# A change to a kernel

A Trainium2 kernel in raw Bass. Each change is traced through the code before it is run; then its result is given, and at the end why.

## The inputs

From the reference program:

~~~python
kernel_name = 'mk_perceiver_d1_seqx_r2_0d6eca'
~~~

The reference program's inputs, by name, type and shape:

~~~text
x: float32 [1, 256, 512]
ctx_1024: float32 [1, 25088, 512]
L0_xattn_Wq: float32 [512, 512]
L0_xattn_bq: float32 [512]
L0_xattn_Wk: float32 [512, 512]
L0_xattn_bk: float32 [512]
L0_xattn_Wv: float32 [512, 512]
L0_xattn_bv: float32 [512]
L0_attn_w_in: float32 [1536, 512]
L0_attn_kernel_offsets: float32 [16, 16]
L0_attn_kernel_amplitudes: float32 [16, 16]
L0_attn_kernel_sharpness: float32 [16, 16]
L0_ffn_Wg: float32 [512, 8]
L0_ffn_W1: float32 [8, 512, 1024]
L0_ffn_W2: float32 [8, 512, 1024]
L0_ffn_W3: float32 [8, 1024, 512]
~~~

## The kernel

This version passes the check below. Parts that the changes do not touch are left out, as marked.

~~~python
from contextlib import ExitStack
import concourse.bass as bass
from concourse import mybir
ALU = mybir.AluOpType
ACT = mybir.ActivationFunctionType
F16 = mybir.dt.float16
F32 = mybir.dt.float32
I32 = mybir.dt.int32
AX = mybir.AxisListType.X
P = 128
D = 512
DT = D // P
T = 256
S = 25088
CH = 512
NCH = S // CH
HC = CH // 2
NB = 8
DK = 64
# ... lines 20 to 27 stand in the diff
K2 = 16
E = 8
HID = 1024
PIECE = 256
NPC = HID // PIECE
NJ = E * NPC
FW_SCALE = 32.0
HH_SCALE = 64.0
def exists(c, n, count=NCH):
    return not isinstance(c, int) or 0 <= c + n < count
def after(c, n, least=0):
    return not isinstance(c, int) or c + n >= least
def back(c, u, lag, per=NB):
    return (c, u - lag) if u >= lag else (c - 1, u - lag + per)
def layer(nc, x, ctxt, wq, bq, wk, bk, wv, bv, w_in, offs, amps, shrp, wg, w1, w2, w3, out):
# ... lines 43 to 55 stand in the diff
        stream = sb("stream", [P, 2, D], F32)
        bn6 = sb("bn6", [P, 2, 6], F32)
        mv = sb("mv", [P, 2, 2], F32)
        rstd = sb("rstd", [P, 2], F32)
        bvb = sb("bvb", [P, D], F32)
        bq_sb = sb("bq_sb", [P, DT], F32)
# ... lines 62 to 64 left out
        l_acc = sb("l_acc", [P, 2 * NB], F32)
        nmax = [sb(f"nmax{i}", [P, 2 * NB], F32) for i in range(2)]
        lsum = [sb(f"lsum{i}", [P, 2 * NB], F32) for i in range(2)]
# ... lines 68 to 74 stand in the diff
        cross = ExitStack()
        ctx_f = [sb(f"ctx_f{i}", [P, DT, CH], F32, cross) for i in range(2)]
        ctx_s = [[sb(f"ctx_s{i}{k}", [P, DT, CH], F16, cross) for k in range(2)] for i in range(2)]
        wk_s = [sb(f"wk_s{k}", [P, DT, D], F16, cross) for k in range(2)]
# ... lines 79 to 101 stand in the diff
        gate = sb("gate", [P, 12, 2, E], F32)
        gone = sb("gone", [P, 8, 2], F32)
        comb = sb("comb", [P, 2 * E], F32)
        x_s = [sb(f"x_s{k}", [P, DT, T], F16) for k in range(2)]
        wst = sb("wst", [P, 4, 3, 1024], F32)
        wsp = [sb(f"wsp{k}", [P, 2, 3, 1024], F16) for k in range(2)]
# ... lines 108 to 115 stand in the diff
        pool_step, ident_ready, sel_ready = sem("pool_step"), sem("ident_ready"), sem("sel_ready")
        dve_step, act_step = sem("dve_step"), sem("act_step")
        rel_ready, tisa_arg, tisa_exp = sem("rel_ready"), sem("tisa_arg"), sem("tisa_exp")
        tisa_summed, tisa_out = sem("tisa_summed"), sem("tisa_out")
        var_ready, root_done = sem("var_ready"), sem("root_done")
        ln_done, ln_turned, xT_ready = sem("ln_done"), sem("ln_turned"), sem("xT_ready")
        q_done, q_ready, w_high, w_split = sem("q_done"), sem("q_ready"), sem("w_high"), sem("w_split")
        state_ready = sem("state_ready")
# ... lines 124 to 149 stand in the diff
            step(1)
            with eng.Fori(2, E - 1, 1) as r:
                step(r)
            step(E - 1)
# ... lines 154 to 184 stand in the diff
                    src = w[j] if isinstance(j, int) else w[bass.ds(j, 1)].rearrange("a p c -> p (a c)")
                    sp.dma_start(wst[:, i, n, :], src).then_inc(piece_loaded[i], 16)
            for i in range(4):
                load_piece(i, i)
            with sp.Fori(4, NJ - 3, 4) as j:
                for i in range(4):
                    sp.wait_ge(piece_low, 3 * (j + (i - 3)))
                    load_piece(j + i, i)
            sp.wait_ge(combined, 2 * E)
            sp.dma_start(out.rearrange("a (t r) d -> t (a r) d", r=2), stream[:, :, :]).then_inc(out_stored, 16)
            sp.wait_ge(out_stored, 16)
        @block.gpsimd
        def _(pool):
            pool.dma_start(bq_sb[:, :], bq).then_inc(small_loaded, 16)
            pool.dma_start(bk_sb[:, :], bk).then_inc(small_loaded, 16)
            pool.dma_start(bvb[:, :], bv.partition_broadcast(P)).then_inc(small_loaded, 16)
            pool.dma_start(tsm[:, 0, :], offs).then_inc(small_loaded, 16)
            pool.dma_start(tsm[:, 1, :], amps).then_inc(small_loaded, 16)
            pool.dma_start(tsm[:, 2, :], shrp).then_inc(small_loaded, 16)
            pool.memset(ident[:, :], 0.0).then_inc(pool_step, 1)
            pool.memset(tsel[:, :, :], 1.0).then_inc(pool_step, 1)
# ... lines 206 to 224 left out
            def rescale(c, half, odd):
# ... lines 226 to 233 left out
                pool.tensor_tensor(out=l_acc[:, cols], in0=l_acc[:, cols], in1=alpha[:, cols],
                                   op=ALU.mult).then_inc(l_step, 1)
# ... lines 236 to 238 left out
                pool.tensor_tensor(out=l_acc[:, cols], in0=l_acc[:, cols], in1=lsum[odd][:, cols],
                                   op=ALU.add).then_inc(scaled, 1)
            def step(c, odd):
                for u in range(NB):
                    if exists(c, 2) and u % 2 == 0:
                        k = c + 2
                        ctx_lows(k, odd, (u // 2,))
                    if exists(c, -1) and u == 1:
                        rescale(c - 1, 1, 1 - odd)
                    if exists(c, 0) and u == 5:
                        rescale(c, 0, odd)
# ... lines 250 to 252 left out
        def _(act):
            def root(i):
# ... lines 255 to 263 stand in the diff
                        act.wait_ge(ctx_loaded[odd], 8 * k + (16 - 8 * odd))
# ... lines 265 to 271 stand in the diff
                                   bias=bk_s[64:128, g:g + 1]).then_inc(proj_high, 1)
                else:
                    act.activation(v_s[odd][0][:, g - 4, :], ps, ACT.Copy).then_inc(proj_high, 1)
            def alphas(c, half):
# ... lines 276 to 278 left out
                if after(c, -1):
                    act.wait_ge(scaled, n - 1)
                act.activation(alpha[:, cols], dmax[:, cols], ACT.Exp).then_inc(alpha_done, 1)
            def step(c, odd):
                for u in range(NB):
# ... lines 284 to 294 stand in the diff
                            act.wait_ge(scaled, 2 * (c - 2) + u // 4 + 1)
                        for r in range(2):
                            col = 2 * u + r
                            ins = act.activation(prob[:, u % 4, r * HC:(r + 1) * HC], ps_s[:, u % 2, r * HC:(r + 1) * HC],
                                                 ACT.Exp, bias=nmax[odd][:, col:col + 1], scale=LOGIT_SCALE,
                                                 accum_out=lsum[odd][:, col:col + 1])
                        ins.then_inc(exp_done, 1)
                    if exists(c, 2) and u % 2 == 0:
                        k = c + 2
                        ctx_highs(k, odd, (u // 2,))
                    if exists(c, -1) and u == 0:
# ... lines 306 to 327 stand in the diff
                    act.wait_ge(t2_done, h - 1)
                for r in range(2):
                    ins = act.activation(prob2[:, h % 2, r * T:(r + 1) * T], logit[:, h % 2, r * T:(r + 1) * T], ACT.Exp,
                                         bias=nmax2[:, h % 2, r:r + 1], accum_out=lsum2[:, r, h:h + 1])
# ... lines 332 to 336 left out
            def piece_highs(j, i, parts):
                for n in parts:
# ... lines 339 to 342 left out
                    act.activation(wsp[0][:, i % 2, n, :], wst[:, i, n, :], ACT.Copy, scale=FW_SCALE).then_inc(piece_high, 1)
            piece_highs(0, 0, range(3))
            act.wait_ge(xT_ready, 6)
            act.activation(x_s[0][:, :, :], xnT[:, :, :], ACT.Copy).then_inc(x_high, 1)
            act.wait_ge(gate_diff, 1)
            act.activation(gone[:, 5, :], gone[:, 4, :], ACT.Exp).then_inc(gate_exp, 1)
            def expert(e):
                for u in range(8):
                    if exists(e, 0, E):
# ... lines 352 to 355 left out
                        act.activation(act_sb[:, u % 2, :], ps_proj[:, u % 2, 0:T], ACT.Silu,
                                       scale=1.0 / FW_SCALE).then_inc(silu_done, 1)
# ... lines 358 to 366 left out
        def _(dve):
            chain, roots = [0], [0]
            def link(ins):
                chain[0] += 1
                ins.then_inc(dve_step, 1)
                dve.wait_ge(dve_step, chain[0])
            def layernorm(src):
                for r in range(2):
                    ins = dve.bn_stats(bn6[:, r, :], src[:, r, :])
                link(ins)
                for r in range(2):
                    ins = dve.bn_aggr(mv[:, r, :], bn6[:, r, :])
                link(ins)
                dve.tensor_scalar(rstd[:, :], mv[:, :, 1], EPS, None, ALU.add).then_inc(var_ready, 1)
                roots[0] += 1
                dve.wait_ge(root_done, roots[0])
                link(dve.reciprocal(rstd[:, :], rstd[:, :]))
                for r in range(2):
                    ins = dve.tensor_scalar(xn[:, r, :], src[:, r, :], mv[:, r, 0:1], rstd[:, r:r + 1],
                                            ALU.subtract, ALU.mult)
                ins.then_inc(ln_done, 1)
            def turned(i):
# ... lines 389 to 410 stand in the diff
            dve.wait_ge(sel_ready, 1)
# ... lines 412 to 438 stand in the diff
                        dve.wait_ge(s_done, NB * c + u + 1)
                        dve.tensor_reduce(cmax[:, u % 4, :], ps_s[:, u % 2, :].rearrange("p (r k) -> p r k", r=2), AX,
# ... lines 441 to 446 left out
                        dve.scalar_tensor_tensor(out=nmax[odd][:, 2 * u:2 * u + 2], in0=cmax[:, u % 4, :], scalar=-LOGIT_SCALE,
                                                 in1=nmax[1 - odd][:, 2 * u:2 * u + 2], op0=ALU.mult,
                                                 op1=ALU.min).then_inc(nmax_done, 1)
# ... lines 450 to 456 stand in the diff
                                ins = dve.scalar_tensor_tensor(out=k_s[po][z0:z1, 2 * g + b, :], in0=ps[a0:a1, :],
                                                               scalar=bk_s[a0:a1, g:g + 1], in1=k_s[po][a0:a1, 2 * g + b, :],
                                                               op0=ALU.add, op1=ALU.subtract)
# ... lines 460 to 470 stand in the diff
                            n = 2 * dc + half
                            dve.wait_ge(nmax_done, NB * dc + 4 * half + 4)
                            if after(dc, -1):
# ... lines 474 to 485 stand in the diff
            link(dve.reciprocal(l_acc[:, :], l_acc[:, :]))
            acc3 = o_acc[:, :, :, :].rearrange("p u r d -> p (u r) d")
            link(dve.tensor_tensor(acc3, acc3, l_acc[:, :].unsqueeze(2).to_broadcast([P, 2 * NB, DK]), ALU.mult))
            for r in range(2):
                ins = dve.scalar_tensor_tensor(out=stream[:, r, :].rearrange("p (u d) -> p u d", u=NB),
                                               in0=o_acc[:, :, r, :], scalar=1.0 / (P_SCALE * W_SCALE),
                                               in1=xb[:, r, :].rearrange("p (u d) -> p u d", u=NB), op0=ALU.mult, op1=ALU.add)
# ... lines 493 to 501 stand in the diff
                if h >= 2:
                    dve.wait_ge(exp2_done, h - 1)
# ... lines 504 to 513 stand in the diff
            for r in range(2):
                ins = dve.tensor_tensor(xn[:, r, :].rearrange("p (h d) -> p h d", h=H2),
# ... lines 516 to 522 stand in the diff
                for n in parts:
                    dve.wait_ge(piece_high, 3 * j + n + 1)
                    dve.scalar_tensor_tensor(out=wsp[1][:, i % 2, n, :], in0=wst[:, i, n, :], scalar=FW_SCALE,
                                             in1=wsp[0][:, i % 2, n, :], op0=ALU.mult, op1=ALU.subtract).then_inc(piece_low, 1)
            piece_lows(0, 0, range(3))
            dve.wait_ge(x_high, 1)
            dve.tensor_tensor(x_s[1][:, :, :], xnT[:, :, :], x_s[0][:, :, :], ALU.subtract).then_inc(x_split, 1)
# ... lines 530 to 558 left out
            def expert(e):
                for u in range(8):
                    if exists(e, 0, E):
# ... lines 562 to 565 left out
                        dve.scalar_tensor_tensor(out=hh[:, u % 2, :], in0=ps_proj[:, u % 2, T:2 * T], scalar=HH_SCALE / FW_SCALE,
                                                 in1=act_sb[:, u % 2, :], op0=ALU.mult, op1=ALU.mult).then_inc(hh_done, 1)
# ... lines 568 to 571 left out
                        dve.tensor_tensor(hh_s[1][:, u % 4, :], hh[:, u % 2, :], hh_s[0][:, u % 4, :],
                                          ALU.subtract).then_inc(hh_low, 1)
                        if exists(j, 0, NJ):
                            piece_lows(j, i, (2,) if u % 2 == 1 else ())
                    if u == 1 and exists(e, -1, E):
                        dve.wait_ge(y_done, 8 * e)
                        for r in range(2):
                            if after(e, -2):
                                dve.wait_ge(combined, 2 * (e - 2) + r + 1)
                            col = e + (E * r - 1)
                            wt = comb[:, col:col + 1] if isinstance(e, int) else comb[:, bass.ds(col, 1)]
                            dve.scalar_tensor_tensor(out=stream[:, r, :], in0=ps_o[:, r, :], scalar=wt, in1=stream[:, r, :],
                                                     op0=ALU.mult, op1=ALU.add).then_inc(combined, 1)
            expert_steps(dve, expert)
        @block.tensor
        def _(pe):
            THREE = ((0, 0), (1, 0), (0, 1))
            def turn(i):
# ... lines 590 to 620 stand in the diff
                            for part in range(2):
# ... lines 622 to 654 stand in the diff
                            pe.wait_ge(added, 2 * vc + vu // 4 - 1)
                        for r in range(2):
                            col = (vu % 4) * 2 * DK + r * DK
# ... lines 658 to 713 stand in the diff
                                    start=(t == 0), stop=(t == DT - 1))
            ins.then_inc(gate_done, 1)
            pe.wait_ge(x_split, 1)
            def expert(e):
                for u in range(8):
                    if exists(e, 0, E):
# ... lines 720 to 724 left out
                        for m in range(2):
                            for t in range(DT):
                                for k, (a, b) in enumerate(THREE):
                                    col = t * PIECE + (u % 2) * P
# ... lines 729 to 777 left out
~~~

## The check

Each version is built for the chip and then run in the instruction-level simulator with its race detector on. The run must end, and the outputs must be finite and agree with the reference within bounds. A version can fail by a data race, a semaphore race, a deadlock, NaN or inf, wrong values, a read of memory that it has not written, or a refusal by the build. The simulator fills memory that was never written with NaN and refuses most reads of bytes that still belong to an earlier tile.

## Change 1, to the kernel above

~~~diff
--- before.py
+++ after.py
@@ -20,8 +20,11 @@
 W_SCALE = 16.0
 Q_SCALE = 4.0
 P_SCALE = 4096.0
+A_SCALE = 16.0
 LOGIT_SCALE = 1.0 / (W_SCALE * Q_SCALE * DK ** 0.5)
 N_START = 1e30
+TURN_LAG = 2
+PV_LAG = 5
 EPS = 1e-5
 H2 = 16
 HD = D // H2
@@ -43,13 +46,12 @@
     with ExitStack() as ctx:
         def sb(name, shape, dt, stack=ctx):
             return stack.enter_context(nc.sbuf_tensor(name, shape, dt))
-        def psum(name):
-            return ctx.enter_context(nc.psum_tensor(name, [P, 2, 512], F32))
+        def psum(name, banks):
+            return ctx.enter_context(nc.psum_tensor(name, [P, banks, 512], F32))
         def sem(name):
             return ctx.enter_context(nc.semaphore(name))
         tisa_dram = nc.dram_tensor("tisa_scores", (H2, 2, T), F32, kind="Internal")
         ident = sb("ident", [P, P], F32)
-        x_sb = sb("x_sb", [P, 2, D], F32)
         xb = sb("xb", [P, 2, D], F32)
         xn = sb("xn", [P, 2, D], F32)
         xnT = sb("xnT", [P, DT, T], F32)
@@ -68,7 +70,7 @@
         dmax = sb("dmax", [P, 2 * NB], F32)
         alpha = sb("alpha", [P, 2 * NB], F32)
         cmax = sb("cmax", [P, 4, 2], F32)
-        tisa = sb("tisa", [P, H2, 3, P], F32)
+        w_in_sb = sb("w_in_sb", [P, DT, 3 * D], F32)
         tsm = sb("tsm", [P, 3, 2], F32)
         nabs = sb("nabs", [P, 2], F32)
         tsel = sb("tsel", [P, 2, H2], F32)
@@ -79,23 +81,25 @@
         wv_s = [sb(f"wv_s{k}", [P, DT, D], F16, cross) for k in range(2)]
         q_s = [sb(f"q_s{k}", [P, NB, T], F16, cross) for k in range(2)]
         prob = sb("prob", [P, 4, 2 * HC], F32, cross)
-        pt_s = [sb(f"pt_s{k}", [P, 4, 512], F16, cross) for k in range(2)]
+        p_s = sb("p_s", [P, 4, 2, 2 * HC], F16, cross)
+        pt_s = sb("pt_s", [P, NB, 2, 4, P], F16, cross)
         setup = ExitStack()
         w_f = [sb(f"w_f{i}", [P, DT, D], F32, setup) for i in range(3)]
         q_f = sb("q_f", [P, DT, T], F32, setup)
+        tisa_e = sb("tisa_e", [P, 2, 2 * T], F32, setup)
         rel = sb("rel", [P, 2 * T], F32, setup)
         reli = sb("reli", [P, 2 * T], I32, setup)
         setup.close()
         k_s = [sb(f"k_s{i}", [P, NB, CH], F16, cross) for i in range(2)]
         v_s = [[sb(f"v_s{i}{k}", [P, 4, D], F16, cross) for k in range(2)] for i in range(2)]
         cross.close()
-        w_in_sb = sb("w_in_sb", [P, DT, 3 * D], F32)
-        kT = sb("kT", [P, DT, T], F32)
-        qT = sb("qT", [P, DT, T], F32)
-        v2 = sb("v2", [P, 2, D], F32)
+        tisa = sb("tisa", [P, H2, 3, P], F32)
+        kT_s = [sb(f"kT_s{k}", [P, DT * T], F16) for k in range(2)]
+        qT_s = [sb(f"qT_s{k}", [P, DT * T], F16) for k in range(2)]
+        v2_s = [sb(f"v2_s{k}", [P, 2 * D], F16) for k in range(2)]
         logit = sb("logit", [P, 2, 2 * T], F32)
         prob2 = sb("prob2", [P, 2, 2 * T], F32)
-        pT2 = sb("pT2", [P, 2, 512], F32)
+        pT2_s = [sb(f"pT2_s{k}", [P, 2, 512], F16) for k in range(2)]
         nmax2 = sb("nmax2", [P, 2, 2], F32)
         lsum2 = sb("lsum2", [P, 2, H2], F32)
         wg_sb = sb("wg_sb", [P, DT, E], F32)
@@ -108,8 +112,11 @@
         act_sb = sb("act_sb", [P, 2, T], F32)
         hh = sb("hh", [P, 2, T], F32)
         hh_s = [sb(f"hh_s{k}", [P, 4, T], F16) for k in range(2)]
-        ps_proj, ps_s, ps_t, ps_o = psum("ps_proj"), psum("ps_s"), psum("ps_t"), psum("ps_o")
-        x_loaded, w_loaded, small_loaded = sem("x_loaded"), sem("w_loaded"), sem("small_loaded")
+        ps_proj, ps_s, ps_o = psum("ps_proj", 4), psum("ps_s", 2), psum("ps_o", 2)
+        turned_p = [sem(f"turned_p{u}") for u in range(NB)]
+        may_turn = sem("may_turn")
+        wk_loaded, wv_loaded = sem("wk_loaded"), sem("wv_loaded")
+        x_loaded, wq_loaded, small_loaded = sem("x_loaded"), sem("wq_loaded"), sem("small_loaded")
         ctx_loaded = [sem("ctx_loaded0"), sem("ctx_loaded1")]
         tisa_stored, tisa_loaded, w_in_loaded = sem("tisa_stored"), sem("tisa_loaded"), sem("w_in_loaded")
         piece_loaded, out_stored = [sem(f"piece_loaded{i}") for i in range(4)], sem("out_stored")
@@ -124,26 +131,29 @@
         ctx_high, ctx_low = sem("ctx_high"), sem("ctx_low")
         proj_done, proj_high, proj_low = sem("proj_done"), sem("proj_high"), sem("proj_low")
         s_done, cmax_done, nmax_done, exp_done = sem("s_done"), sem("cmax_done"), sem("nmax_done"), sem("exp_done")
-        t_done, pt_high, pt_low, pv_done = sem("t_done"), sem("pt_high"), sem("pt_low"), sem("pv_done")
+        p_high, p_low, pv_done = sem("p_high"), sem("p_low"), sem("pv_done")
         dmax_done, alpha_done, scaled, added = sem("dmax_done"), sem("alpha_done"), sem("scaled"), sem("added")
         l_step = sem("l_step")
         stream_ready = sem("stream_ready")
-        qkv_done, k2_ready, q2_ready, v2_ready = sem("qkv_done"), sem("k2_ready"), sem("q2_ready"), sem("v2_ready")
+        qkv_done, qkv_high, qkv_low = sem("qkv_done"), sem("qkv_high"), sem("qkv_low")
         s2_done, logit_done, nmax2_done, exp2_done = sem("s2_done"), sem("logit_done"), sem("nmax2_done"), sem("exp2_done")
-        t2_done, pt2_ready, pv2_done = sem("t2_done"), sem("pt2_ready"), sem("pv2_done")
+        t2_done, pt2_high, pt2_low, pv2_done = sem("t2_done"), sem("pt2_high"), sem("pt2_low"), sem("pv2_done")
         gate_done, gate_diff, gate_exp, x_high, x_split = sem("gate_done"), sem("gate_diff"), sem("gate_exp"), sem("x_high"), sem("x_split")
         piece_high, piece_low = sem("piece_high"), sem("piece_low")
         hg_done, silu_done, hh_done, hh_high, hh_low = sem("hg_done"), sem("silu_done"), sem("hh_done"), sem("hh_high"), sem("hh_low")
         y_done, combined = sem("y_done"), sem("combined")
+        LOOP_END = NCH - 5
         CROSS_PV = NB * NCH
+        KQV = ((kT_s, ps_proj[:, 0:2, :].rearrange("p b c -> p (b c)")), (qT_s, ps_proj[:, 2:4, :].rearrange("p b c -> p (b c)")),
+               (v2_s, ps_o[:, :, :].rearrange("p b c -> p (b c)")))
         block = ctx.enter_context(nc.Block())
         def cross_steps(eng, step):
             for c in (-1, 0, 1):
                 step(c, c % 2)
-            with eng.Fori(2, NCH - 3, 2) as r:
+            with eng.Fori(2, LOOP_END - 1, 2) as r:
                 step(r, 0)
                 step(r + 1, 1)
-            for c in range(NCH - 3, NCH + 1):
+            for c in range(LOOP_END, NCH + 1):
                 step(c, c % 2)
         def expert_steps(eng, step):
             step(0)
@@ -154,31 +164,33 @@
             step(E)
         @block.sync
         def _(sp):
-            sp.dma_start(x_sb[:, :, :], x.rearrange("a (t r) d -> t (a r) d", r=2)).then_inc(x_loaded, 16)
-            sp.dma_start(w_f[0][:, :, :], wq).then_inc(w_loaded, 16)
-            sp.dma_start(w_f[1][:, :, :], wk).then_inc(w_loaded, 16)
-            sp.dma_start(ctx_f[0][:, :, :], ctxt[0]).then_inc(ctx_loaded[0], 16)
-            sp.dma_start(w_f[2][:, :, :], wv).then_inc(w_loaded, 16)
-            sp.dma_start(ctx_f[1][:, :, :], ctxt[1]).then_inc(ctx_loaded[1], 16)
+            def load_chunk(k, odd):
+                src = ctxt[k] if isinstance(k, int) else ctxt[bass.ds(k, 1)].rearrange("a p t c -> p (a t) c")
+                sp.dma_start(ctx_f[odd][:, :, :], src).then_inc(ctx_loaded[odd], 16)
+            sp.dma_start(stream[:, :, :], x.rearrange("a (t r) d -> t (a r) d", r=2)).then_inc(x_loaded, 16)
+            sp.dma_start(w_f[1][:, :, :], wk).then_inc(wk_loaded, 16)
+            load_chunk(0, 0)
+            sp.dma_start(w_f[2][:, :, :], wv).then_inc(wv_loaded, 16)
+            sp.dma_start(w_f[0][:, :, :], wq).then_inc(wq_loaded, 16)
+            load_chunk(1, 1)
+            sp.wait_ge(ctx_low, DT)
+            load_chunk(2, 0)
+            sp.dma_start(w_in_sb[:, :, :], w_in).then_inc(w_in_loaded, 16)
             sp.wait_ge(tisa_out, 1)
             sp.dma_start(tisa_dram.ap().rearrange("h o m -> h (o m)"), reli[0:H2, :].bitcast(F32)).then_inc(tisa_stored, 16)
-            def load_chunk(k, odd):
-                sp.wait_ge(ctx_high, DT * (k - 1))
-                sp.wait_ge(ctx_low, DT * (k - 1))
-                sp.dma_start(ctx_f[odd][:, :, :], ctxt[bass.ds(k, 1)].rearrange("a p t c -> p (a t) c")
-                             if not isinstance(k, int) else ctxt[k]).then_inc(ctx_loaded[odd], 16)
-            with sp.Fori(2, NCH - 1, 2) as k:
-                load_chunk(k, 0)
-                load_chunk(k + 1, 1)
-            load_chunk(NCH - 1, (NCH - 1) % 2)
+            def step(c, odd):
+                if exists(c, 4):
+                    sp.wait_ge(ctx_high, DT * (c + 3))
+                    sp.wait_ge(ctx_low, DT * (c + 3))
+                    load_chunk(c + 4, odd)
+            cross_steps(sp, step)
+            sp.wait_ge(pv_done, CROSS_PV)
+            sp.wait_ge(scaled, 2 * NCH)
+            sp.wait_ge(added, 2 * NCH)
             sp.wait_ge(tisa_stored, 16)
             for i, (odd, m) in enumerate(((0, 0), (1, 0), (0, 1))):
                 diagonal = bass.AP(tisa_dram, odd * T + m, [[1, P], [2 * T, H2], [1, P]])
                 sp.dma_start(tisa[:, :, i, :], diagonal).then_inc(tisa_loaded, 16)
-            sp.wait_ge(pv_done, CROSS_PV)
-            sp.wait_ge(scaled, 2 * NCH)
-            sp.wait_ge(added, 2 * NCH)
-            sp.dma_start(w_in_sb[:, :, :], w_in).then_inc(w_in_loaded, 16)
             sp.dma_start(wg_sb[:, :, :], wg).then_inc(w_in_loaded, 16)
             def load_piece(j, i):
                 for n, w in enumerate((w1, w2, w3)):
@@ -255,9 +267,6 @@
                 act.wait_ge(var_ready, i + 1)
                 act.activation(rstd[:, :], rstd[:, :], ACT.Sqrt).then_inc(root_done, 1)
             root(0)
-            for i, w_s in ((1, wk_s), (2, wv_s)):
-                act.wait_ge(w_loaded, 48)
-                act.activation(w_s[0][:, :, :], w_f[i][:, :, :], ACT.Copy, scale=W_SCALE).then_inc(w_high, 1)
             def ctx_highs(k, odd, pieces):
                 for t in pieces:
                     if t == 0:
@@ -265,7 +274,7 @@
                     act.activation(ctx_s[odd][0][:, t, :], ctx_f[odd][:, t, :], ACT.Copy).then_inc(ctx_high, 1)
             def proj_highs(c, g, odd):
                 act.wait_ge(proj_done, NB * c + g + 1)
-                ps = ps_proj[:, g % 2, :]
+                ps = ps_proj[:, g % 4, :]
                 if g < 4:
                     act.activation(k_s[odd][0:64, 2 * g, :], ps[0:64, :], ACT.Identity, bias=bk_s[0:64, g:g + 1])
                     act.activation(k_s[odd][64:128, 2 * g + 1, :], ps[64:128, :], ACT.Identity,
@@ -284,11 +293,21 @@
                     pc, pg = (c, NB - 1) if u == 0 else (c + 1, u - 1)
                     if exists(pc, 0):
                         proj_highs(pc, pg, odd if u == 0 else 1 - odd)
-                    tc, tu = back(c, u, 3)
+                    tc, tu = back(c, u, TURN_LAG)
                     if exists(tc, 0):
-                        act.wait_ge(t_done, NB * tc + tu + 1)
-                        act.activation(pt_s[0][:, tu % 4, :], ps_t[:, tu % 2, :], ACT.Copy,
-                                       scale=P_SCALE).then_inc(pt_high, 1)
+                        act.wait_ge(p_low, NB * tc + tu + 1)
+                        if after(tc, -1):
+                            act.wait_ge(pv_done, NB * (tc - 1) + tu + 1)
+                        act.sem_inc(may_turn, 1)
+                        act.dma_start_transpose(pt_s[:, tu, :, :, :].rearrange("p k b q -> p (k b) q"),
+                                                p_s[:, tu % 4, :, :].rearrange("p k c -> p (k c)")).then_inc(turned_p[tu], 16)
+                    tc, tu = back(c, u, 1)
+                    if exists(tc, 0):
+                        act.wait_ge(exp_done, NB * tc + tu + 1)
+                        fc, fu = back(c, u, 5)
+                        if exists(fc, 0):
+                            act.wait_ge(turned_p[fu], 16 * fc + 16)
+                        act.activation(p_s[:, tu % 4, 0, :], prob[:, tu % 4, :], ACT.Copy, scale=P_SCALE).then_inc(p_high, 1)
                     if exists(c, 0):
                         act.wait_ge(nmax_done, NB * c + u + 1)
                         if u % 4 == 0 and after(c, -2):
@@ -306,22 +325,24 @@
                         alphas(c - 1, 1)
                     if exists(c, 0) and u == 4:
                         alphas(c, 0)
+            act.wait_ge(wk_loaded, 16)
+            act.activation(wk_s[0][:, :, :], w_f[1][:, :, :], ACT.Copy, scale=W_SCALE).then_inc(w_high, 1)
             ctx_highs(0, 0, range(DT))
             for g in range(2):
                 act.wait_ge(tisa_arg, g + 1)
-                act.activation(q_f[:, 2 * g:2 * g + 2, :], q_f[:, 2 * g:2 * g + 2, :], ACT.Exp).then_inc(tisa_exp, 1)
+                act.activation(tisa_e[:, g, :], tisa_e[:, g, :], ACT.Exp).then_inc(tisa_exp, 1)
+            act.wait_ge(wv_loaded, 16)
+            act.activation(wv_s[0][:, :, :], w_f[2][:, :, :], ACT.Copy, scale=W_SCALE).then_inc(w_high, 1)
             cross_steps(act, step)
             root(1)
-            act.wait_ge(qkv_done, 1)
-            act.activation(kT[:, :, :].rearrange("p t c -> p (t c)"),
-                           ps_proj[:, :, :].rearrange("p b c -> p (b c)"), ACT.Copy).then_inc(k2_ready, 1)
-            act.wait_ge(qkv_done, 3)
-            act.activation(v2[:, :, :], ps_o[:, :, :], ACT.Copy).then_inc(v2_ready, 1)
+            for i, (parts, ps) in enumerate(KQV):
+                act.wait_ge(qkv_done, i + 1)
+                act.activation(parts[0][:, :], ps, ACT.Copy, scale=A_SCALE).then_inc(qkv_high, 1)
             def copy_turned(h):
                 act.wait_ge(t2_done, h + 1)
                 if h >= 2:
                     act.wait_ge(pv2_done, h - 1)
-                act.activation(pT2[:, h % 2, :], ps_t[:, h % 2, :], ACT.Copy).then_inc(pt2_ready, 1)
+                act.activation(pT2_s[0][:, h % 2, :], ps_proj[:, 2 + h % 2, :], ACT.Copy, scale=P_SCALE).then_inc(pt2_high, 1)
             for h in range(H2):
                 act.wait_ge(nmax2_done, h + 1)
                 if h >= 2:
@@ -389,22 +410,26 @@
                 for r in range(2):
                     dve.wait_ge(ln_turned, 2 * i + r + 1)
                     dve.tensor_copy(xnT[:, :, r * P:(r + 1) * P],
-                                    ps_t[:, r, :].rearrange("p (t c) -> p t c", t=DT)).then_inc(xT_ready, 1)
+                                    ps_s[:, r, :].rearrange("p (t c) -> p t c", t=DT)).then_inc(xT_ready, 1)
             dve.memset(nmax[1][:, :], N_START)
             dve.memset(o_acc[:, :, :, :], 0.0)
             link(dve.memset(l_acc[:, :], 0.0))
             dve.wait_ge(x_loaded, 16)
-            layernorm(x_sb)
+            layernorm(stream)
+            dve.wait_ge(w_high, 1)
+            dve.scalar_tensor_tensor(out=wk_s[1][:, :, :], in0=w_f[1][:, :, :], scalar=W_SCALE, in1=wk_s[0][:, :, :],
+                                     op0=ALU.mult, op1=ALU.subtract).then_inc(w_split, 1)
+            turned(0)
             dve.wait_ge(small_loaded, 96)
             dve.tensor_scalar(bk_s[:, :], bk_sb[:, :], W_SCALE, None, ALU.mult)
             for r in range(2):
-                ins = dve.tensor_tensor(xb[:, r, :], x_sb[:, r, :], bvb[:, :], ALU.add)
+                ins = dve.tensor_tensor(xb[:, r, :], stream[:, r, :], bvb[:, :], ALU.add)
             ins.then_inc(state_ready, 1)
             dve.wait_ge(rel_ready, 1)
             dve.scalar_tensor_tensor(out=nabs[:, :], in0=tsm[:, 2, :], scalar=-1.0, in1=tsm[:, 2, :], op0=ALU.mult, op1=ALU.min)
             link(dve.tensor_copy(rel[:, :], reli[:, :]))
             for g in range(2):
-                d = q_f[:, 2 * g:2 * g + 2, :].rearrange("p a b -> p (a b)")
+                d = tisa_e[:, g, :]
                 link(dve.tensor_scalar(d, rel[:, :], tsm[:, 0, g:g + 1], None, ALU.subtract))
                 dve.scalar_tensor_tensor(out=d, in0=d, scalar=nabs[:, g:g + 1], in1=d, op0=ALU.mult,
                                          op1=ALU.mult).then_inc(tisa_arg, 1)
@@ -412,27 +437,27 @@
             for g in range(2):
                 ins = dve.tensor_scalar(tsel[:, g, :], tsel[:, g, :], tsm[:, 1, g:g + 1], None, ALU.mult)
             ins.then_inc(sel_ready, 1)
-            turned(0)
-            for i, w_s in ((1, wk_s), (2, wv_s)):
-                dve.wait_ge(w_high, i)
-                dve.scalar_tensor_tensor(out=w_s[1][:, :, :], in0=w_f[i][:, :, :], scalar=W_SCALE, in1=w_s[0][:, :, :],
-                                         op0=ALU.mult, op1=ALU.subtract).then_inc(w_split, 1)
-            dve.wait_ge(tisa_summed, 1)
-            dve.tensor_copy(reli[0:H2, :].bitcast(F32), ps_s[0:H2, 0, :]).then_inc(tisa_out, 1)
-            dve.wait_ge(q_done, 1)
-            for t in range(DT):
-                ins = dve.tensor_scalar(q_f[:, t, :], ps_proj[:, t // 2, (t % 2) * T:(t % 2 + 1) * T], bq_sb[:, t:t + 1],
-                                        Q_SCALE, ALU.add, ALU.mult)
-            link(ins)
+            dve.wait_ge(w_high, 2)
+            dve.scalar_tensor_tensor(out=wv_s[1][:, :, :], in0=w_f[2][:, :, :], scalar=W_SCALE, in1=wv_s[0][:, :, :],
+                                     op0=ALU.mult, op1=ALU.subtract).then_inc(w_split, 1)
             halves = ((0, 64), (64, 128))
-            for b, (a0, a1) in enumerate(halves):
-                for z0, z1 in halves:
-                    ins = dve.tensor_copy(q_s[0][z0:z1, b::2, :], q_f[a0:a1, :, :])
-            link(ins)
-            for b, (a0, a1) in enumerate(halves):
-                for z0, z1 in halves:
-                    ins = dve.tensor_tensor(q_s[1][z0:z1, b::2, :], q_f[a0:a1, :, :], q_s[0][a0:a1, b::2, :], ALU.subtract)
-            ins.then_inc(q_ready, 1)
+            def tisa_scores():
+                dve.wait_ge(tisa_summed, 1)
+                dve.tensor_copy(reli[0:H2, :].bitcast(F32), ps_s[0:H2, 0, :]).then_inc(tisa_out, 1)
+            def split_q():
+                dve.wait_ge(q_done, 1)
+                for t in range(DT):
+                    ins = dve.tensor_scalar(q_f[:, t, :], ps_o[:, t // 2, (t % 2) * T:(t % 2 + 1) * T], bq_sb[:, t:t + 1],
+                                            Q_SCALE, ALU.add, ALU.mult)
+                link(ins)
+                for b, (a0, a1) in enumerate(halves):
+                    for z0, z1 in halves:
+                        ins = dve.tensor_copy(q_s[0][z0:z1, b::2, :], q_f[a0:a1, :, :])
+                link(ins)
+                for b, (a0, a1) in enumerate(halves):
+                    for z0, z1 in halves:
+                        ins = dve.tensor_tensor(q_s[1][z0:z1, b::2, :], q_f[a0:a1, :, :], q_s[0][a0:a1, b::2, :], ALU.subtract)
+                ins.then_inc(q_ready, 1)
             def step(c, odd):
                 for u in range(NB):
                     if exists(c, 0):
@@ -450,7 +475,7 @@
                     pc, g = (c, NB - 1) if u == 0 else (c + 1, u - 1)
                     if exists(pc, 0):
                         po = odd if u == 0 else 1 - odd
-                        ps = ps_proj[:, g % 2, :]
+                        ps = ps_proj[:, g % 4, :]
                         dve.wait_ge(proj_high, NB * pc + g + 1)
                         if g < 4:
                             for b, (a0, a1), (z0, z1) in ((0, halves[0], halves[1]), (1, halves[1], halves[0])):
@@ -460,11 +485,11 @@
                         else:
                             ins = dve.tensor_tensor(v_s[po][1][:, g - 4, :], ps, v_s[po][0][:, g - 4, :], ALU.subtract)
                         ins.then_inc(proj_low, 1)
-                    tc, tu = back(c, u, 3)
+                    tc, tu = back(c, u, 1)
                     if exists(tc, 0):
-                        dve.wait_ge(pt_high, NB * tc + tu + 1)
-                        dve.scalar_tensor_tensor(out=pt_s[1][:, tu % 4, :], in0=ps_t[:, tu % 2, :], scalar=P_SCALE,
-                                                 in1=pt_s[0][:, tu % 4, :], op0=ALU.mult, op1=ALU.subtract).then_inc(pt_low, 1)
+                        dve.wait_ge(p_high, NB * tc + tu + 1)
+                        dve.scalar_tensor_tensor(out=p_s[:, tu % 4, 1, :], in0=prob[:, tu % 4, :], scalar=P_SCALE,
+                                                 in1=p_s[:, tu % 4, 0, :], op0=ALU.mult, op1=ALU.subtract).then_inc(p_low, 1)
                     for half, (dc, dodd) in ((1, (c - 1, 1 - odd)), (0, (c, odd))):
                         if u == (0 if half else 4) and exists(dc, 0):
                             cols = slice(NB * half, NB * half + NB)
@@ -474,12 +499,16 @@
                                 dve.wait_ge(alpha_done, n - 1)
                             dve.tensor_tensor(dmax[:, cols], nmax[dodd][:, cols], nmax[1 - dodd][:, cols],
                                               ALU.subtract).then_inc(dmax_done, 1)
-                    if u in (0, 4) and exists(c, -1):
+                    if u in (1, 5) and exists(c, -1):
                         half, n = u // 4, 2 * (c - 1) + u // 4
                         dve.wait_ge(pv_done, NB * (c - 1) + 4 * half + 4)
                         dve.wait_ge(scaled, n + 1)
                         acc = o_acc[:, 4 * half:4 * half + 4, :, :].rearrange("p u r d -> p (u r d)")
                         dve.tensor_tensor(acc, acc, ps_o[:, half, :], ALU.add).then_inc(added, 1)
+                    if isinstance(c, int) and c == -1 and u == 2:
+                        tisa_scores()
+                    if isinstance(c, int) and c == -1 and u == 5:
+                        split_q()
             cross_steps(dve, step)
             dve.wait_ge(scaled, 2 * NCH)
             dve.wait_ge(added, 2 * NCH)
@@ -493,9 +522,14 @@
             link(ins)
             layernorm(stream)
             turned(1)
-            dve.wait_ge(qkv_done, 2)
-            dve.tensor_copy(qT[:, :, :].rearrange("p t c -> p (t c)"),
-                            ps_s[:, :, :].rearrange("p b c -> p (b c)")).then_inc(q2_ready, 1)
+            for i, (parts, ps) in enumerate(KQV):
+                dve.wait_ge(qkv_high, i + 1)
+                dve.scalar_tensor_tensor(out=parts[1][:, :], in0=ps, scalar=A_SCALE, in1=parts[0][:, :], op0=ALU.mult,
+                                         op1=ALU.subtract).then_inc(qkv_low, 1)
+            def low_turned(h):
+                dve.wait_ge(pt2_high, h + 1)
+                dve.scalar_tensor_tensor(out=pT2_s[1][:, h % 2, :], in0=ps_proj[:, 2 + h % 2, :], scalar=P_SCALE,
+                                         in1=pT2_s[0][:, h % 2, :], op0=ALU.mult, op1=ALU.subtract).then_inc(pt2_low, 1)
             dve.wait_ge(tisa_loaded, 48)
             for h in range(H2):
                 dve.wait_ge(s2_done, h + 1)
@@ -504,10 +538,13 @@
                 bias = bass.AP(tisa, h * 3 * P + 2 * P - 1, [[H2 * 3 * P, P], [P, 2], [-1, 2 * P]])
                 dve.scalar_tensor_tensor(out=logit[:, h % 2, :].rearrange("p (r k) -> p r k", r=2),
                                          in0=ps_s[:, h % 2, :].rearrange("p (r k) -> p r k", r=2),
-                                         scalar=float(HD) ** -0.5, in1=bias, op0=ALU.mult, op1=ALU.add).then_inc(logit_done, 1)
+                                         scalar=float(HD) ** -0.5 / A_SCALE ** 2, in1=bias, op0=ALU.mult, op1=ALU.add).then_inc(logit_done, 1)
                 dve.wait_ge(logit_done, h + 1)
                 dve.tensor_reduce(nmax2[:, h % 2, :], logit[:, h % 2, :].rearrange("p (r k) -> p r k", r=2), AX, ALU.max,
                                   negate=True).then_inc(nmax2_done, 1)
+                if h >= 1:
+                    low_turned(h - 1)
+            low_turned(H2 - 1)
             dve.wait_ge(exp2_done, H2)
             link(dve.reciprocal(lsum2[:, :, :], lsum2[:, :, :]))
             dve.wait_ge(pv2_done, H2)
@@ -516,7 +553,8 @@
                                         ps_proj[:, r, :].rearrange("p (h d) -> p h d", h=H2),
                                         lsum2[:, r, :].unsqueeze(2).to_broadcast([P, H2, HD]), ALU.mult)
             link(ins)
-            link(dve.tensor_tensor(stream[:, :, :], stream[:, :, :], xn[:, :, :], ALU.add))
+            link(dve.scalar_tensor_tensor(out=stream[:, :, :], in0=xn[:, :, :], scalar=1.0 / (P_SCALE * A_SCALE),
+                                          in1=stream[:, :, :], op0=ALU.mult, op1=ALU.add))
             layernorm(stream)
             turned(2)
             def piece_lows(j, i, parts):
@@ -590,31 +628,31 @@
                 pe.wait_ge(ln_done, i + 1)
                 for r in range(2):
                     for t in range(DT):
-                        ins = pe.transpose(ps_t[:, r, t * P:(t + 1) * P], xn[:, r, t * P:(t + 1) * P], ident[:, :])
+                        ins = pe.transpose(ps_s[:, r, t * P:(t + 1) * P], xn[:, r, t * P:(t + 1) * P], ident[:, :])
                     ins.then_inc(ln_turned, 1)
             pe.wait_ge(ident_ready, 1)
             turn(0)
-            pe.wait_ge(sel_ready, 2)
-            pe.wait_ge(tisa_exp, 2)
-            for g in range(2):
-                ins = pe.matmul(ps_s[0:H2, 0, :], tsel[:, g, :], q_f[:, 2 * g:2 * g + 2, :].rearrange("p a b -> p (a b)"),
-                                start=(g == 0), stop=(g == 1))
-            ins.then_inc(tisa_summed, 1)
-            pe.wait_ge(w_loaded, 48)
-            pe.wait_ge(xT_ready, 2)
-            for e in range(DT):
-                for t in range(DT):
-                    ins = pe.matmul(ps_proj[:, e // 2, (e % 2) * T:(e % 2 + 1) * T], w_f[0][:, t, e * P:(e + 1) * P],
-                                    xnT[:, t, :], start=(t == 0), stop=(t == DT - 1))
-            ins.then_inc(q_done, 1)
-            pe.wait_ge(w_split, 2)
-            pe.wait_ge(q_ready, 1)
-            pe.wait_ge(tisa_stored, 16)
+            def tisa_scores():
+                pe.wait_ge(sel_ready, 2)
+                pe.wait_ge(tisa_exp, 2)
+                pe.wait_ge(xT_ready, 2)
+                for g in range(2):
+                    ins = pe.matmul(ps_s[0:H2, 0, :], tsel[:, g, :], tisa_e[:, g, :], start=(g == 0), stop=(g == 1))
+                ins.then_inc(tisa_summed, 1)
+            def project_q():
+                pe.wait_ge(wq_loaded, 16)
+                for e in range(DT):
+                    for t in range(DT):
+                        ins = pe.matmul(ps_o[:, e // 2, (e % 2) * T:(e % 2 + 1) * T], w_f[0][:, t, e * P:(e + 1) * P],
+                                        xnT[:, t, :], start=(t == 0), stop=(t == DT - 1))
+                ins.then_inc(q_done, 1)
             def step(c, odd):
                 for u in range(NB):
                     if exists(c, 0):
                         if u % 2 == 0:
                             pe.wait_ge(proj_low, NB * c + u // 2 + 1)
+                        if isinstance(c, int) and c == 0 and u == 0:
+                            pe.wait_ge(q_ready, 1)
                         if u >= 2 or after(c, -1):
                             pe.wait_ge(exp_done, NB * c + u - 1)
                         for r in range(2):
@@ -622,33 +660,10 @@
                                 ins = pe.matmul(ps_s[:, u % 2, r * HC:(r + 1) * HC], q_s[part][:, u, r * P:(r + 1) * P],
                                                 k_s[odd][:, u, r * HC:(r + 1) * HC], start=(part == 0), stop=(part == 1))
                         ins.then_inc(s_done, 1)
-                    if exists(c, 1):
-                        if u == 0:
-                            pe.wait_ge(ctx_low, DT * (c + 2))
-                        if u >= 2 or after(c, 0):
-                            pe.wait_ge(proj_low, NB * c + NB + u - 1)
-                        cs = ctx_s[1 - odd]
-                        for t in range(DT):
-                            for n, (a, b) in enumerate(THREE):
-                                if u < 4:
-                                    lhsT, rhs = wk_s[a][:, t, u * P:(u + 1) * P], cs[b][:, t, :]
-                                else:
-                                    lhsT, rhs = cs[b][:, t, (u - 4) * P:(u - 3) * P], wv_s[a][:, t, :]
-                                ins = pe.matmul(ps_proj[:, u % 2, :], lhsT, rhs, start=(t == 0 and n == 0),
-                                                stop=(t == DT - 1 and n == 2))
-                        ins.then_inc(proj_done, 1)
-                    tc, tu = back(c, u, 2)
-                    if exists(tc, 0):
-                        pe.wait_ge(exp_done, NB * tc + tu + 1)
-                        if tu >= 2 or after(tc, -1):
-                            pe.wait_ge(pt_low, NB * tc + tu - 1)
-                        for i in range(4):
-                            ins = pe.transpose(ps_t[:, tu % 2, i * P:(i + 1) * P], prob[:, tu % 4, i * P:(i + 1) * P], ident[:, :])
-                        ins.then_inc(t_done, 1)
-                    vc, vu = back(c, u, 4)
+                    vc, vu = back(c, u, PV_LAG)
                     if exists(vc, 0):
-                        vodd = odd if u >= 4 else 1 - odd
-                        pe.wait_ge(pt_low, NB * vc + vu + 1)
+                        vodd = odd if u >= PV_LAG else 1 - odd
+                        pe.wait_ge(turned_p[vu], 16 * vc + 16)
                         if vu == 0:
                             pe.wait_ge(proj_low, NB * vc + NB)
                         if vu % 4 == 0 and after(vc, -1):
@@ -658,56 +673,84 @@
                             for i in range(2):
                                 tile = 2 * r + i
                                 for n, (a, b) in enumerate(THREE):
-                                    ins = pe.matmul(ps_o[:, vu // 4, col:col + DK], pt_s[a][:, vu % 4, tile * P:(tile + 1) * P],
+                                    ins = pe.matmul(ps_o[:, vu // 4, col:col + DK], pt_s[:, vu, a, tile, :],
                                                     v_s[vodd][b][:, tile, vu * DK:(vu + 1) * DK],
                                                     start=(i == 0 and n == 0), stop=(i == 1 and n == 2))
                         ins.then_inc(pv_done, 1)
+                    if exists(c, 1):
+                        if u == 0:
+                            pe.wait_ge(ctx_low, DT * (c + 2))
+                        if isinstance(c, int) and c == -1 and u in (0, 4):
+                            pe.wait_ge(w_split, 1 + u // 4)
+                        if u >= 4 or after(c, 0):
+                            pe.wait_ge(proj_low, NB * c + NB + u - 3)
+                        cs = ctx_s[1 - odd]
+                        for t in range(DT):
+                            for n, (a, b) in enumerate(THREE):
+                                if u < 4:
+                                    lhsT, rhs = wk_s[a][:, t, u * P:(u + 1) * P], cs[b][:, t, :]
+                                else:
+                                    lhsT, rhs = cs[b][:, t, (u - 4) * P:(u - 3) * P], wv_s[a][:, t, :]
+                                ins = pe.matmul(ps_proj[:, u % 4, :], lhsT, rhs, start=(t == 0 and n == 0),
+                                                stop=(t == DT - 1 and n == 2))
+                        ins.then_inc(proj_done, 1)
+                    if isinstance(c, int) and c == -1 and u == 1:
+                        tisa_scores()
+                    if isinstance(c, int) and c == -1 and u == 3:
+                        project_q()
+                    if isinstance(c, int) and c == -1 and u == NB - 1:
+                        pe.wait_ge(tisa_stored, 16)
             cross_steps(pe, step)
             turn(1)
             pe.wait_ge(xT_ready, 4)
-            pe.wait_ge(w_in_loaded, 32)
-            for base, ps in ((0, ps_proj), (2 * D, ps_s)):
+            pe.wait_ge(w_in_loaded, 16)
+            for base, b in ((0, 0), (2 * D, 2)):
                 for e in range(DT):
                     for t in range(DT):
-                        ins = pe.matmul(ps[:, e // 2, (e % 2) * T:(e % 2 + 1) * T], w_in_sb[:, t, base + e * P:base + (e + 1) * P],
-                                        xnT[:, t, :], start=(t == 0), stop=(t == DT - 1))
+                        ins = pe.matmul(ps_proj[:, b + e // 2, (e % 2) * T:(e % 2 + 1) * T],
+                                        w_in_sb[:, t, base + e * P:base + (e + 1) * P], xnT[:, t, :], start=(t == 0),
+                                        stop=(t == DT - 1))
                 ins.then_inc(qkv_done, 1)
             for r in range(2):
                 for t in range(DT):
                     ins = pe.matmul(ps_o[:, r, :], xnT[:, t, r * P:(r + 1) * P], w_in_sb[:, t, D:2 * D],
                                     start=(t == 0), stop=(t == DT - 1))
             ins.then_inc(qkv_done, 1)
-            pe.wait_ge(k2_ready, 1)
-            pe.wait_ge(q2_ready, 1)
+            pe.wait_ge(qkv_low, 2)
             for h in range(H2 + 2):
                 if h < H2:
                     if h >= 2:
                         pe.wait_ge(logit_done, h - 1)
-                    rows = slice(HD * (h % 4), HD * (h % 4 + 1))
+                    rows, col = slice(HD * (h % 4), HD * (h % 4 + 1)), (h // 4) * T
                     for r in range(2):
-                        ins = pe.matmul(ps_s[:, h % 2, r * T:(r + 1) * T], qT[rows, h // 4, r * P:(r + 1) * P],
-                                        kT[rows, h // 4, :], start=True, stop=True)
+                        for n, (a, b) in enumerate(THREE):
+                            ins = pe.matmul(ps_s[:, h % 2, r * T:(r + 1) * T], qT_s[a][rows, col + r * P:col + (r + 1) * P],
+                                            kT_s[b][rows, col:col + T], start=(n == 0), stop=(n == 2))
                     ins.then_inc(s2_done, 1)
                 if 1 <= h <= H2:
                     g = h - 1
                     pe.wait_ge(exp2_done, g + 1)
                     if g >= 2:
-                        pe.wait_ge(pt2_ready, g - 1)
+                        pe.wait_ge(pt2_low, g - 1)
                     for i in range(4):
-                        ins = pe.transpose(ps_t[:, g % 2, i * P:(i + 1) * P], prob2[:, g % 2, i * P:(i + 1) * P], ident[:, :])
+                        ins = pe.transpose(ps_proj[:, 2 + g % 2, i * P:(i + 1) * P], prob2[:, g % 2, i * P:(i + 1) * P], ident[:, :])
                     ins.then_inc(t2_done, 1)
                 if h >= 2:
                     g = h - 2
-                    pe.wait_ge(pt2_ready, g + 1)
+                    pe.wait_ge(pt2_low, g + 1)
                     if g == 0:
-                        pe.wait_ge(v2_ready, 1)
+                        pe.wait_ge(qkv_low, 3)
                     for r in range(2):
                         for s in range(2):
-                            ins = pe.matmul(ps_proj[:, r, g * HD:(g + 1) * HD], pT2[:, g % 2, (2 * r + s) * P:(2 * r + s + 1) * P],
-                                            v2[:, s, g * HD:(g + 1) * HD], start=(s == 0), stop=(s == 1))
+                            for n, (a, b) in enumerate(THREE):
+                                ins = pe.matmul(ps_proj[:, r, g * HD:(g + 1) * HD],
+                                                pT2_s[a][:, g % 2, (2 * r + s) * P:(2 * r + s + 1) * P],
+                                                v2_s[b][:, s * D + g * HD:s * D + (g + 1) * HD],
+                                                start=(s == 0 and n == 0), stop=(s == 1 and n == 2))
                     ins.then_inc(pv2_done, 1)
             turn(2)
             pe.wait_ge(xT_ready, 6)
+            pe.wait_ge(w_in_loaded, 32)
             for r in range(2):
                 for t in range(DT):
                     ins = pe.matmul(ps_s[:, 0, r * E:(r + 1) * E], xnT[:, t, r * P:(r + 1) * P], wg_sb[:, t, :],
~~~

### Trace

1. Hunks in order.
- Constants A_SCALE, TURN_LAG=2, PV_LAG=5.
- psum takes a bank count; x_sb removed; w_in_sb swaps place with tisa.
- pt_s becomes p_s [P,4,2,512] and pt_s [P,8,2,4,128], F16; tisa_e joins setup.
- kT_s, qT_s, v2_s, pT2_s as F16 pairs.
- PSUM: ps_proj 4, ps_s 2, ps_o 2 banks, 8 in all; ps_t gone; turned_p[0..7], may_turn, wk/wv/wq_loaded.
- qkv_high/low, pt2_high/low, p_high/low; LOOP_END=44; KQV.
- SP: x into stream, early w_in load, chunk loads via cross_steps, tisa load after them.
- ACT: DMA transpose of p_s, high copy from prob, weight highs moved, KQV highs.
- DVE: lows, tisa_scores and split_q inside step -1, adds at u in (1,5).
- PE: transposes into ps_s and ps_proj banks 2-3, PV before projection, split matmuls.

2. SBUF peak during cross, bytes per partition. Persistent: ident 512, xb/xn/xnT/stream 16384, bvb 2048, o_acc 4096, small tiles about 1000, w_in_sb 24576: about 48.6K. Cross: ctx_f 16384, ctx_s 16384, wk_s/wv_s 16384, q_s 8192, prob 8192, p_s 8192, pt_s 16384 = 90112. Setup: 24576+4096+4096+2048+2048 = 36864. Total about 175.6K, well below the roughly 208 KiB usable in the Trainium skill, SBUF page.

3. Loop cover. NCH=49. Fori(2,43,2) gives r=2..42, steps 2..43; the tail is 44..49. SP's exists(c,4) is unchecked in the loop: c=43 loads chunk 47, c=44 loads 48, c=45 none. In bounds. Parity: c=-1 has odd=1 and loads chunk 3 into ctx_f[1].

4. Chunk reloads. Chunk c+4 overwrites chunk c+2 after ctx_high and ctx_low reach 4(c+3), which covers chunks 0..c+2. Chunk 2 waits only `ctx_low >= DT`. A low part is formed from the high part; the Pool lines of ctx_lows are left out. The ACT wait 8k+16-8·odd gives 16, 16, 32, 32 for k=0..3. Chunk 2 is issued after chunk 0 has been consumed, so ctx_loaded[0] has one DMA in flight.

5. w_in_loaded has two increments. PE waits 16 after `xT_ready >= 4`. Can wg's increment meet that wait? w_in is issued at the start; wg is issued after SP waits on pv_done, scaled, added and tisa_stored. No SP line waits on w_in_loaded before issuing wg. PE's wait of 16 is also not ordered before wg's issue: SP passes `added >= 98`, while PE reaches its wait later, after turn(1) and xT_ready 4. The Trainium skill, DMA page, says completion is not FIFO per issuing engine, and that with two DMAs in flight on one semaphore the later one's engine completions can fill the count. So by w_in_loaded alone, `pe.wait_ge(w_in_loaded, 16)` could be met by wg's increments, or by a mix. In the passing version both were covered by one wait of 32. No printed line has any engine observe w_in_loaded at 16 before wg issues. The strongly ordered write of tisa_stored covers only the engines that store uses; it has 16 partitions, so 16 engines, and SP waits `tisa_stored >= 16` before wg. On the chip that makes w_in's data landed, by engine sharing.

6. setup space reused by k_s and v_s. k_s[0], k_s[1] take 8192 bytes each, v_s four of 4096; with setup order w_f[0], w_f[1], w_f[2] (8192 each), q_f, tisa_e, rel, reli, a stack reuse puts k_s[0] on w_f[0], k_s[1] on w_f[1], v_s[0] on w_f[2], v_s[1][0] on q_f, v_s[1][1] on tisa_e. Placement is the allocator's and is not printed.

7. First writes into k_s. In step c=-1, u=1: pc=0, pg=0, parity `1 - odd` = 0. ACT writes `k_s[0][0:64, 0, :]` after only `proj_done >= 1`. PE's project_q reads w_f[0] at c=-1, u=3, after `wq_loaded`. ACT waits neither wq_loaded nor q_done before this write. The old guards `w_split 2`, `q_ready`, `tisa_stored` ahead of all projections were removed. Under the placement of step 6, k_s[0] blocks 0-1 overwrite w_f[0] bytes 0..2047, i.e. `w_f[0][:, 0, :]`, unordered with project_q's read. PE at u=3 does not wait proj_low (the wait starts at u>=4), so the write and read are unordered or the read finds k_s's bytes.

8. Is the list order certain? `w_f = [sb(f"w_f{i}"...) for i in range(3)]` is printed directly after `setup = ExitStack()` and `k_s = [... for i in range(2)]` directly after `setup.close()`. rel and reli lie beyond 32768 and are not overlaid; `tisa_stored` at u=7 of c=-1 guards what chunk 1 writes later. The overlap of k_s[0] with w_f[0] follows if freed space is reused from its base, which the passing code's guards and the close pattern indicate. This comes at the very start of the run, long before step 5's wait.

9. Timing at that place. The SP order is x, wk, chunk 0, wv, wq. Projection 0 needs wk split and ctx_low 4; wq lands near that time. ACT must first pass wv_loaded, tisa exps and the wv copy, then writes k_s[0]. No semaphore chain from wq_loaded reaches ACT: PE waits on it only at u=3, after proj_done 1. The write by ACT thus has no order through wq_loaded against the wq DMA write to the same bytes. That pair is met first, before project_q's read: PE needs u=1, tisa_scores, u=2, u=3 projections while ACT writes right after projection 0.

10. Transposes. All issue from ACT, one stream; F16, 128 partitions, SBUF destination: legal. p_s slot tu%4 is rewritten after turned_p of the unit four earlier; pt_s[tu] after pv_done of the previous chunk. turned_p[u] has one DMA in flight. The shape [128,1024] to [128,8,128] depends on the builder. prob slot reuse at exp: the high copy of unit u-4 and the low read are covered by the p_low wait for u-2.

11. PSUM. tisa_scores writes ps_s bank 0 after xT_ready 2. split_q reads ps_o before PV, closed by q_ready. Projection bank u%4 waits proj_low of four earlier. Phase two: ps_proj reuse follows qkv_low 2 and pt2_low.

12. Weighing. The earliest fault is ACT's k_s[0] write over w_f[0], unordered with project_q. It may surface as a race or, should the write come first and ownership be tracked, as a refused read of w_f[0]. The w_in_loaded doubt comes much later. The forecast is a data race.

Verdict before the run: it fails with a data race (chance of passing: 14 in 100).

### Result

The version failed with a data race.

~~~text
RaceCondition: Single-core race (core 0)
READ(w_f0) without proper synchronization with prior op WRITE(k_s0) which is Activation instruction #11, but this READ is only synchronized with Activation instructions through #8.
Prior Instruction I-485 : ACT Activation wait:S[proj_done]>=1 out=[dt.float16@k_s0_set:[[4096, 64], [1, 512]]] in=[dt.float32@ps_proj_set:[[2048, 64], [1, 512]], dt.float32@bk_s_set:[[4, 64], [1, 1]], 1, 0] func=ActivationFunctionType.Identity 
Current Instruction I-3563 :  PE Matmult wait:S[wq_loaded]>=16 out=[dt.float32@ps_o_set:[[1024, 128], [1, 256]]] in=[dt.float32@xnT_set:[[1024, 128], [1, 256]], dt.float32@w_f0_set:[[2048, 128], [1, 128]]] start_tensor_calc=True stop_tensor_calc=False tile_size=(128, 128) tile_position=(0, 0) 
~~~

## Trying a fix

Step 7 found it: ACT #11, released by `proj_done` 1, writes `k_s0` over `w_f0` before PE's I-3563, released by `wq_loaded` 16, reads it. Giving `w_f[1]` the first slot supplies spent bytes. Step 5's doubt of a `w_in_loaded` race is met too, by an SP wait before `wg`.

~~~diff
--- before.py
+++ after.py
@@ -85,5 +85,5 @@
         pt_s = sb("pt_s", [P, NB, 2, 4, P], F16, cross)
         setup = ExitStack()
-        w_f = [sb(f"w_f{i}", [P, DT, D], F32, setup) for i in range(3)]
+        w_f = {i: sb(f"w_f{i}", [P, DT, D], F32, setup) for i in (1, 0, 2)}
         q_f = sb("q_f", [P, DT, T], F32, setup)
         tisa_e = sb("tisa_e", [P, 2, 2 * T], F32, setup)
@@ -192,4 +192,5 @@
                 diagonal = bass.AP(tisa_dram, odd * T + m, [[1, P], [2 * T, H2], [1, P]])
                 sp.dma_start(tisa[:, :, i, :], diagonal).then_inc(tisa_loaded, 16)
+            sp.wait_ge(w_in_loaded, 16)
             sp.dma_start(wg_sb[:, :, :], wg).then_inc(w_in_loaded, 16)
             def load_piece(j, i):
~~~

`k_s[0]` now lands on `w_f[1]`, whose readers finish before `w_split` 1 and projection 0. `w_f[0]` lies under `k_s[1]`, first written after PE has passed `project_q` on its way to chunk 1. Sizes are unchanged. The added SP wait meets a load issued long before, so it cannot deadlock. Left-out lines, the untested DMA transpose and phase-two reuse of the banks may still hide a fault; a pass is more likely than not. Chance of passing: 76 in 100.

The patched version passed the check.

The passing run confirms that the two hunks together leave nothing the check reports; it was not run on a chip. The reordered `w_f` cures the fault and gives up no part of the change. No run tested the SP wait alone, and none reported the `w_in_loaded` "race" that the try names. By step 5's reading, `tisa_stored` already makes the data of `w_in` landed on a chip, so there the wait likely adds only an explicit order.

## Why change 1 failed

The rule comes from the code and the message: a buffer on freed space may be written only after the last read of the earlier one. In the passing kernel the Q matmuls and `pe.wait_ge(q_ready, 1)` stood before every projection, so `proj_done` carried that order to ACT; the change moved the matmuls into step -1 and the wait into step 0.

A chip can be harmed: the Trainium skill, "Trainium Architecture — The Big Picture", says that engines synchronize only through semaphores, so K values can replace wq before PE reads it (not run).

The trace in hindsight. Step 7 decided it, naming the reported pair. It rested on the guessed placement of steps 6 and 8, which the message confirms for `k_s0` and `w_f0`.

Step 9, "That pair is met first": the message reports PE's read, not the wq DMA. Step 8, "guards what chunk 1 writes later", is wrong under its own placement: `tisa_stored` orders the DMA's read of `reli`, and the same step puts `reli` beyond the bytes that `k_s` and `v_s` reuse. Step 4 rested on left-out Pool lines.

On step 5's `w_in_loaded` doubt: the failing run stopped earlier, and the patched version has SP wait for `w_in` before it issues the load of `wg`.

To carry over. When a change moves the last read of a setup buffer into a pipelined loop, check which buffers are allocated after its stack's `close()`, and find a semaphore chain from that read to their first write.
